# A change to a kernel

A Trainium2 kernel in Tile for eight cores. Each change is traced through the code before it is run; then its result is given, and at the end why.

## The inputs

From the reference program:

~~~python
kernel_name = 'mk_seq_postln_d1_jaxref_r4_5dc73c'
_drawn_inputs = setup_float32
def setup_float32(seed: int=0):
    np.random.seed(seed)
    _w = jnp.asarray
    def _L0_attn_setup():
        import jax, jax.numpy as jnp
        import numpy as np
        B, L, D = (8, 1024, 256)
        key = jax.random.key(0)
        k1, k2, k3, k4, k5 = jax.random.split(key, 5)
        s = 1.0 / np.sqrt(D)
        return {'x': jax.random.normal(k1, (B, L, D), dtype=jnp.float32), 'Wg': jax.random.uniform(k2, (1, D), dtype=jnp.float32, minval=-s, maxval=s), 'bg': jax.random.uniform(k3, (1,), dtype=jnp.float32, minval=-s, maxval=s), 'Wout': jax.random.uniform(k4, (D, D), dtype=jnp.float32, minval=-s, maxval=s), 'bout': jax.random.uniform(k5, (D,), dtype=jnp.float32, minval=-s, maxval=s)}
    _L0_attn_in = _L0_attn_setup()
    def _L0_ffn_setup():
        import jax, jax.numpy as jnp
        import numpy as np
        DIM = 256
        def _reference_tuple_inner(x, W_r, W_k, W_v, mu_r, mu_k):
            B, T, C = x.shape
            x_prev = jnp.concatenate([jnp.zeros((B, 1, C), x.dtype), x[:, :-1, :]], axis=1)
            xr = mu_r * x + (1.0 - mu_r) * x_prev
            xk = mu_k * x + (1.0 - mu_k) * x_prev
            r = jax.nn.sigmoid(jnp.einsum('btc,dc->btd', xr, W_r))
            k = jnp.einsum('btc,dc->btd', xk, W_k)
            k_act = jnp.square(jax.nn.relu(k))
            out = r * jnp.einsum('btc,dc->btd', k_act, W_v)
            new_state = x[:, -1, :]
            return (out, new_state)
        key = jax.random.key(0)
        ks = jax.random.split(key, 6)
        B, T, C = (8, 512, DIM)
        x = jax.random.normal(ks[0], (B, T, C), dtype=jnp.float32)
        s = 1.0 / np.sqrt(C)
        W_r = jax.random.uniform(ks[1], (C, C), jnp.float32, -s, s)
        W_k = jax.random.uniform(ks[2], (C, C), jnp.float32, -s, s)
        W_v = jax.random.uniform(ks[3], (C, C), jnp.float32, -s, s)
        mu_r = jax.random.uniform(ks[4], (C,), jnp.float32)
        mu_k = jax.random.uniform(ks[5], (C,), jnp.float32)
        return {'x': x, 'W_r': W_r, 'W_k': W_k, 'W_v': W_v, 'mu_r': mu_r, 'mu_k': mu_k}
    _L0_ffn_in = _L0_ffn_setup()
    _d = {'L0_attn_x': _L0_attn_in['x'], 'L0_attn_Wg': _L0_attn_in['Wg'], 'L0_attn_bg': _L0_attn_in['bg'], 'L0_attn_Wout': _L0_attn_in['Wout'], 'L0_attn_bout': _L0_attn_in['bout'], 'L0_ffn_W_r': _L0_ffn_in['W_r'], 'L0_ffn_W_k': _L0_ffn_in['W_k'], 'L0_ffn_W_v': _L0_ffn_in['W_v'], 'L0_ffn_mu_r': _L0_ffn_in['mu_r'], 'L0_ffn_mu_k': _L0_ffn_in['mu_k']}
    _x0 = _d['L0_attn_x']
    _d['L0_attn_x'] = jax.random.normal(jax.random.fold_in(jax.random.key(0), 1), (2, 2048, 256), dtype=_x0.dtype)
    del _x0
    return _d
def setup_float32(seed=0):
    import zlib
    import numpy as np
    out = dict(_drawn_inputs(seed))
    spreads = {}
    factors = {'L0_ffn_W_r': 3.084, 'L0_ffn_mu_r': 6.452}
    for name, (base, spread) in spreads.items():
        noise = np.random.default_rng([zlib.crc32(name.encode()), seed]).standard_normal(out[name].shape)
        drawn = base * np.exp(spread * noise) if base else spread * noise
        out[name] = jnp.asarray(drawn.astype(out[name].dtype))
    for name, factor in factors.items():
        out[name] = (out[name] * factor).astype(out[name].dtype)
    return out
def setup_inputs():
    return {k: jnp.asarray(v).astype(jnp.bfloat16) for k, v in setup_float32(0).items()}
~~~

## The kernel

This version passes the check below.

~~~python
from contextlib import ExitStack
from concourse import bass, mybir
from concourse.libnrt import (
    PhysicalAddress,
    get_dma_mask_from_physical,
    logical_to_physical_core_id,
)
from concourse.masks import make_identity
BF = mybir.dt.bfloat16
F32 = mybir.dt.float32
ACT = mybir.ActivationFunctionType
OP = mybir.AluOpType
POOL = mybir.EngineType.Pool
SP = mybir.EngineType.SP
NODE = 128
P = 128
T = 512
C = 256
NT = 4
EPS = 1e-5
N_WARM = 4
def input_shard_spec():
    return {"L0_attn_x": ("core_a", ("core_b", "hbm"), None)}
def _phys(node_id_4):
    return [logical_to_physical_core_id(lg, node_id_4, trn_type="TRN2") for lg in range(NODE)]
def _mask(src, dst, taken, n):
    free = get_dma_mask_from_physical(src, dst) & ~taken
    es = [e for e in range(16) if free >> e & 1][:n]
    assert len(es) == n
    return sum(1 << e for e in es)
def kernel(tc, ins, outs):
    nc = tc.nc
    x = ins["L0_attn_x"]
    out = outs[0]
    n_arms = NODE if _phys(0) == _phys(1) else 4 * NODE
    H = T // 2
    with ExitStack() as es:
        cst = es.enter_context(tc.sbuf_pool(name="cst", bufs=1))
        sb = es.enter_context(tc.sbuf_pool(name="sb", bufs=1))
        wk = es.enter_context(tc.sbuf_pool(name="wk", bufs=3))
        psy = es.enter_context(tc.psum_pool(name="psy", bufs=1))
        ps = es.enter_context(tc.psum_pool(name="ps", bufs=5))
        es.enter_context(
            tc.manual_schedule(
                engines={
                    mybir.EngineType.PE,
                    mybir.EngineType.Activation,
                    mybir.EngineType.DVE,
                    mybir.EngineType.Pool,
                }
            )
        )
        def bank(shape, dt, name):
            return ps.tile(shape, dt, name=name, tag="ps")
        rcvE = sb.tile([3, C], BF, name="rcvE")
        rcvP = sb.tile([3, 2], F32, name="rcvP")
        rcvX = sb.tile([1, C], BF, name="rcvX")
        dumE = sb.tile([1, 3, C], BF, name="dumE")
        dumP = sb.tile([3, 2], F32, name="dumP")
        dumX = sb.tile([1, C], BF, name="dumX")
        gat = [sb.tile([P, 8, C], BF, name=f"gat{j}") for j in range(NT)]
        o = [sb.tile([P, C], BF, name=f"o{j}") for j in range(NT)]
        xn = sb.tile([P, NT, C], BF, name="xn")
        xv = x[0].rearrange("(j p) c -> p j c", p=P)
        for i in range(2):
            nc.sync.dma_start(out=xn[:, 2 * i : 2 * i + 2, :], in_=xv[:, 2 * i : 2 * i + 2, :])
        wg = cst.tile([P, 2], BF, name="wg")
        bg = cst.tile([P, 1], BF, name="bg")
        wnat = {}
        mus = {}
        def load_w(k):
            w = cst.tile([P, 2, C], BF, name="n_" + k)
            nc.sync.dma_start(out=w[:], in_=ins[k].rearrange("(h p) c -> p h c", p=P))
            wnat[k] = w
        def load_mu(k):
            m = cst.tile([P, 2], BF, name="b_" + k)
            nc.sync.dma_start(out=m[:], in_=ins[k].rearrange("(h p) -> p h", p=P))
            mus[k] = m
        load_w("L0_attn_Wout")
        load_w("L0_ffn_W_k")
        bout = cst.tile([1, C], BF, name="bout")
        nc.sync.dma_start(out=bout[:], in_=ins["L0_attn_bout"][None, :])
        load_mu("L0_ffn_mu_k")
        load_mu("L0_ffn_mu_r")
        load_w("L0_ffn_W_r")
        load_w("L0_ffn_W_v")
        warm = cst.tile([P, T], BF, name="warm")
        nc.vector.memset(warm[:], 0.0)
        scr = cst.tile([P, 1], F32, name="scr")
        nc.scalar.activation(scr[:], warm[:, 0:1], ACT.Sigmoid)
        nc.gpsimd.dma_start(out=wg[:], in_=ins["L0_attn_Wg"][0].rearrange("(h p) -> p h", p=P))
        nc.gpsimd.dma_start(out=bg[:], in_=ins["L0_attn_bg"][None, :].broadcast_to([P, 1]))
        imp = cst.tile([P, H], BF, name="imp")
        nc.vector.memset(imp[:, P:H], 0.0)
        make_identity(nc, imp[:, 0:P])
        ident = imp[:, 0:P]
        nc.vector.memset(rcvE[:], 0.0)
        nc.vector.memset(rcvP[:], 1.0)
        nc.vector.memset(rcvX[:], 0.0)
        ones = cst.tile([1, P], BF, name="ones")
        nc.vector.memset(ones[:], 1.0)
        mhalf = cst.tile([P, 1], F32, name="mhalf")
        nc.vector.memset(mhalf[:], -0.5)
        wps = psy.tile([P, T], F32, name="wps")
        def warm_pe(n, w=T):
            for _ in range(n):
                nc.tensor.matmul(wps[:, 0:w], warm[:, 0:P], warm[:, 0:w], start=True, stop=True)
        warm_pe(N_WARM)
        with tc.collective(
            replica_groups=[list(range(8))],
            shared_outs=[t[:] for t in (rcvE, rcvP, rcvX, dumE, dumP, dumX, *gat)],
            sems=3 + NT,
        ) as cc:
            semE, semP, semX = cc.sems[0:3]
            semG = cc.sems[3:]
            def arms(engines):
                for arm in tc.SwitchCoreId(engines, n=n_arms):
                    phys = _phys(arm.node_id_4 & 1)
                    r = arm.logical % 8
                    yield phys, arm.logical - r, r
            def send(phys, src, dst, out_ap, in_ap, sem, mask):
                pa = PhysicalAddress.from_phys(phys[dst])
                cc.remote_dma(out_ap, in_ap, remote_sem=sem, pid=pa.pnc, routing_id=pa.rid, dma_engine_mask=mask)
            xT = sb.tile([P, 2, T], BF, name="xT")
            def x_transpose(t):
                pt = bank([P, 2, H], BF, f"pt{t}")
                for h in range(2):
                    for i in range(2):
                        nc.tensor.transpose(
                            pt[:, h, i * P : (i + 1) * P], xn[:, 2 * t + i, h * P : (h + 1) * P], ident
                        )
                return pt
            def x_evac(t, pt):
                nc.scalar.copy(xT[:, 0, t * H : (t + 1) * H], pt[:, 0, :])
                nc.vector.tensor_copy(xT[:, 1, t * H : (t + 1) * H], pt[:, 1, :])
            wgb = cst.tile([P, 2, P], BF, name="wgb")
            fbg = cst.tile([P, 2], F32, name="fbg")
            for h in range(2):
                nc.gpsimd.tensor_copy(wgb[:, h, :], wg[:, h : h + 1].broadcast_to([P, P]))
            nc.gpsimd.tensor_copy(fbg[:, 0:1], bg[:])
            nc.gpsimd.tensor_scalar(fbg[:, 1:2], bg[:], -1.0, None, OP.mult)
            pt0 = x_transpose(0)
            x_evac(0, pt0)
            pt1 = x_transpose(1)
            x_evac(1, pt1)
            def w_transpose(k):
                pt = bank([P, 2, C], BF, "wpt")
                for i in range(2):
                    for q in range(2):
                        nc.tensor.transpose(pt[:, i, q * P : (q + 1) * P], wnat[k][:, q, i * P : (i + 1) * P], ident)
                return pt
            zp = []
            def gate_mm(t):
                z = bank([P, H], F32, f"z{t}")
                for h in range(2):
                    nc.tensor.matmul(z[:], wgb[:, h, :], xT[:, h, t * H : (t + 1) * H], start=h == 0, stop=h == 1)
                zp.append(z)
            a = sb.tile([P, T], F32, name="a")
            def gate_act(t):
                nc.scalar.activation(a[:, t * H : (t + 1) * H], zp[t][:], ACT.Sigmoid, bias=fbg[:, 1:2], scale=-1.0)
            gate_mm(0)
            gate_act(0)
            wop = w_transpose("L0_attn_Wout")
            woT = cst.tile([P, 2, C], BF, name="woT")
            nc.vector.tensor_copy(woT[:], wop[:])
            gate_mm(1)
            zc = bank([P, NT], F32, "zc")
            for j in range(NT):
                for h in range(2):
                    nc.tensor.matmul(
                        zc[:, j : j + 1], xT[:, h, j * P : (j + 1) * P], wg[:, h : h + 1], start=h == 0, stop=h == 1
                    )
            gate_act(1)
            g = sb.tile([P, NT], F32, name="g")
            nc.scalar.activation(g[:], zc[:], ACT.Sigmoid, bias=fbg[:, 0:1])
            A = [sb.tile([P, H if j % 2 == 0 else P], BF, name=f"A{j}") for j in range(NT)]
            def decay(j):
                lo = j * P
                n = A[j].shape[1]
                nc.vector.tensor_tensor_scan(A[j][:], a[:, lo : lo + n], imp[:, 0:n], 0.0, OP.mult, OP.add)
            for j in range(NT):
                decay(j)
            yb = [psy.tile([P, 2, C], F32, name=f"y{i}") for i in range(2)]
            y = [yb[j // 2][:, j % 2, :] for j in range(NT)]
            def acc(j, lhsT, rhs, start=False):
                nc.tensor.matmul(y[j], lhsT, rhs, start=start, stop=True, skip_group_check=True)
            def dec(i, j):
                off = (j - i) * P
                return A[i][:, off : off + P]
            for j in range(NT):
                acc(j, ident, xn[:, j, :], start=j % 2 == 0)
            xw = sb.tile([P, NT, C], BF, name="xw")
            xps = []
            for i in range(2):
                xp = bank([P, 2, C], F32, "xp")
                for u in range(2):
                    j = 2 * i + u
                    for h in range(2):
                        nc.tensor.matmul(xp[:, u, :], xT[:, h, j * P : (j + 1) * P], woT[:, h, :], start=h == 0, stop=h == 1)
                    xps.append(xp[:, u, :])
                for u in range(2):
                    j = 2 * i + u
                    nc.scalar.mul(xw[:, j, :], xps[j], g[:, j : j + 1])
            sc = sb.tile([1, 2, 3], BF, name="sc")
            nc.gpsimd.tensor_copy(sc[:, 0, :], a[0:1, 0:1].broadcast_to([1, 3]))
            pa = sb.tile([1, 1], F32, name="pa")
            nc.gpsimd.tensor_tensor(pa[:], a[0:1, 0:1], a[0:1, H : H + 1], OP.mult)
            nc.gpsimd.tensor_tensor(
                sc[:, 1, :], pa[:].broadcast_to([1, 3]), A[0][0:1, H - 1 : H].broadcast_to([1, 3]), OP.mult
            )
            for j in range(NT):
                acc(j, ones[:], bout[:])
            wkp = w_transpose("L0_ffn_W_k")
            ewA = bank([1, C], F32, "ewA")
            nc.tensor.matmul(ewA[:], A[0][:, H - 1 : H], xw[:, 0, :], start=True, stop=False)
            nc.tensor.matmul(ewA[:], A[1][:, P - 1 : P], xw[:, 1, :], start=False, stop=True)
            payA = sb.tile([1, C], BF, name="payA")
            nc.vector.tensor_scalar(payA[:], ewA[:], a[0:1, H : H + 1], None, OP.mult)
            for j in (0, 1):
                for i in range(0, j + 1):
                    acc(j, dec(i, j), xw[:, i, :])
            bc = bank([3, T], F32, "bc")
            nc.tensor.matmul(bc[:, 0:H], sc[:, 0, :], A[0][0:1, :], start=True, stop=True)
            nc.tensor.matmul(bc[:, H:T], sc[:, 1, :], A[2][0:1, :], start=True, stop=True)
            pp = sb.tile([3, 1], F32, name="pp")
            nc.vector.tensor_copy(pp[:], bc[:, T - 1 : T])
            ew = bank([1, C], F32, "ew")
            nc.tensor.matmul(ew[:], A[2][:, H - 1 : H], xw[:, 2, :], start=True, stop=False)
            nc.tensor.matmul(ew[:], A[3][:, P - 1 : P], xw[:, 3, :], start=False, stop=False)
            nc.tensor.matmul(ew[:], A[2][0:1, H - 1 : H], payA[:], start=False, stop=True)
            payE = sb.tile([1, C], BF, name="payE")
            nc.scalar.copy(payE[:], ew[:])
            for j in (2, 3):
                acc(j, A[2][0:1, (j - 2) * P : (j - 1) * P], payA[:])
            for phys, base, r in arms([POOL]):
                s, me = r % 4, base + r
                b4 = base + r - s
                taken = 0
                for d in (1, 2):
                    dst = b4 + (s + d) % 4
                    m = _mask(phys[me], phys[dst], taken, 1)
                    taken |= m
                    tgt = rcvP if s + d < 4 else dumP
                    if d == 1:
                        send(phys, me, dst, tgt[1:3, 0:1], pp[0:2, :], semP, m)
                    else:
                        send(phys, me, dst, tgt[2:3, 1:2], pp[0:1, :], semP, m)
                for d in (1, 2, 3):
                    dst = b4 + (s + d) % 4
                    m = _mask(phys[me], phys[dst], taken, 1)
                    taken |= m
                    tgt = rcvE[d - 1 : d, :] if s + d < 4 else dumE[0:1, d - 1, :]
                    send(phys, me, dst, tgt, payE[:], semE, m)
            for j in (2, 3):
                for i in range(2, j + 1):
                    acc(j, dec(i, j), xw[:, i, :])
            wrp = w_transpose("L0_ffn_W_r")
            m12 = {}
            for mk in ("L0_ffn_mu_k", "L0_ffn_mu_r"):
                mc = cst.tile([P, 2], F32, name="mc_" + mk)
                md = cst.tile([P, 2], F32, name="md_" + mk)
                nc.gpsimd.tensor_copy(mc[:], mus[mk][:])
                nc.gpsimd.tensor_scalar(md[:], mc[:], -1.0, 1.0, OP.mult, OP.add)
                m12[mk] = (mc, md)
            wk1 = cst.tile([P, 2, C], BF, name="wk1")
            wk2 = cst.tile([P, 2, C], BF, name="wk2")
            wr1 = cst.tile([P, 2, C], BF, name="wr1")
            wr2 = cst.tile([P, 2, C], BF, name="wr2")
            wvT = cst.tile([P, 2, C], BF, name="wvT")
            for m, w in enumerate((wk1, wk2)):
                for i in range(2):
                    nc.vector.tensor_scalar(w[:, i, :], wkp[:, i, :], m12["L0_ffn_mu_k"][m][:, i : i + 1], None, OP.mult)
            for m, w in enumerate((wr1, wr2)):
                for i in range(2):
                    nc.scalar.mul(w[:, i, :], wrp[:, i, :], m12["L0_ffn_mu_r"][m][:, i : i + 1])
            wvp = w_transpose("L0_ffn_W_v")
            nc.scalar.copy(wvT[:], wvp[:])
            cc.wait_inc(semP, 2, acquire=[rcvP[:], dumP[:]])
            cAc = sb.tile([3, T], BF, name="cAc")
            nc.vector.tensor_scalar(cAc[:], bc[:], rcvP[:, 0:1], rcvP[:, 1:2], OP.mult, OP.mult)
            cc.wait_inc(semE, 3, acquire=[rcvE[:], dumE[:]])
            warm_pe(2)
            L = (0, 1, 3, 2)
            for j in L:
                acc(j, cAc[:, j * P : (j + 1) * P], rcvE[:])
            warm_pe(4)
            def stats(src):
                st = wk.tile([P, 6], F32, name="st")
                mv = wk.tile([P, 2], F32, name="mv")
                nc.vector.bn_stats(st[:], src)
                nc.vector.bn_aggr(mv[:], st[:])
                rs = wk.tile([P, 1], F32, name="rs")
                nc.vector.tensor_scalar(rs[:], mv[:, 1:2], EPS, None, OP.add)
                rq = wk.tile([P, 1], F32, name="rq")
                nc.gpsimd.tensor_tensor(rq[:], rs[:], mhalf[:], OP.pow)
                return mv, rq
            x1 = sb.tile([P, NT, C], BF, name="x1")
            x1T = sb.tile([P, 2, T + 2], BF, name="x1T")
            st1 = {}
            def bn1(j):
                st1[j] = stats(y[j])
            def norm1(j):
                mv, rs = st1[j]
                nm = wk.tile([P, 1], F32, name="nm")
                nc.vector.tensor_scalar(nm[:], mv[:, 0:1], rs[:], -1.0, OP.mult, OP.mult)
                nc.scalar.activation(x1[:, j, :], y[j], ACT.Identity, bias=nm[:], scale=rs[:])
            def tr1(j):
                pt = bank([P, 2, P], BF, "x1pt")
                for h in range(2):
                    nc.tensor.transpose(pt[:, h, :], x1[:, j, h * P : (h + 1) * P], ident)
                nc.scalar.copy(x1T[:, :, 2 + j * P : 2 + (j + 1) * P], pt[:])
            def send_x():
                for phys, base, r in arms([POOL]):
                    s, me = r % 4, base + r
                    dst = base + r - s + (s + 1) % 4
                    tgt = rcvX if s < 3 else dumX
                    send(phys, me, dst, tgt[:], x1[P - 1 : P, 3, :], semX, _mask(phys[me], phys[dst], 0, 1))
            def halo():
                cc.wait_inc(semX, 1, acquire=[rcvX[:], dumX[:]])
                hp = bank([P, 2], F32, "hp")
                for h in range(2):
                    nc.tensor.matmul(hp[:, h : h + 1], rcvX[:, h * P : (h + 1) * P], ones[:, 0:1], start=True, stop=True)
                nc.scalar.copy(x1T[:, :, 1:2], hp[:])
            kps, rps, kas, rgs, vps, st2, y2s = {}, {}, {}, {}, {}, {}, {}
            def mm_k(j):
                cur = [x1T[:, h, 2 + j * P : 2 + (j + 1) * P] for h in range(2)]
                prv = [x1T[:, h, 1 + j * P : 1 + (j + 1) * P] for h in range(2)]
                kp = bank([P, 2, P], F32, "kp")
                for q in range(2):
                    n = 0
                    for w, s_ in ((wk1, cur), (wk2, prv)):
                        for h in range(2):
                            nc.tensor.matmul(kp[:, q, :], w[:, h, q * P : (q + 1) * P], s_[h], start=n == 0, stop=n == 3)
                            n += 1
                rp = bank([P, C], F32, "rp")
                n = 0
                for w, s_ in ((wr1, cur), (wr2, prv)):
                    for h in range(2):
                        nc.tensor.matmul(rp[:], s_[h], w[:, h, :], start=n == 0, stop=n == 3)
                        n += 1
                kps[j], rps[j] = kp, rp
            def act_k(j):
                kr = wk.tile([P, 2, P], BF, name="kr")
                ka = wk.tile([P, 2, P], BF, name="ka")
                nc.scalar.activation(kr[:], kps[j][:], ACT.Relu)
                nc.scalar.activation(ka[:], kr[:], ACT.Square)
                rg = wk.tile([P, C], F32, name="rg")
                nc.scalar.activation(rg[:], rps[j][:], ACT.Sigmoid)
                kas[j], rgs[j] = ka, rg
            def mm_v(j):
                vp = bank([P, C], F32, "vp")
                for q in range(2):
                    nc.tensor.matmul(vp[:], kas[j][:, q, :], wvT[:, q, :], start=q == 0, stop=q == 1)
                vps[j] = vp
            def dve_y(j):
                rv = wk.tile([P, C], BF, name="rv")
                nc.vector.tensor_tensor(rv[:], vps[j][:], rgs[j][:], OP.mult)
                y2 = wk.tile([P, C], BF, name="y2")
                nc.vector.tensor_tensor(y2[:], rv[:], x1[:, j, :], OP.add)
                y2s[j] = y2
                st2[j] = stats(y2[:])
            def norm2(j):
                mv, rs = st2[j]
                nc.vector.tensor_scalar(o[j][:], y2s[j][:], mv[:, 0:1], rs[:], OP.subtract, OP.mult)
                for phys, base, r in arms([POOL]):
                    me = base + r
                    if r:
                        send(
                            phys, me, base, gat[j][:, r, :], o[j][:], semG[j],
                            get_dma_mask_from_physical(phys[me], phys[base]),
                        )
            bn1(0)
            bn1(1)
            norm1(0)
            tr1(0)
            bn1(3)
            norm1(1)
            tr1(1)
            bn1(2)
            norm1(3)
            mm_k(1)
            send_x()
            act_k(1)
            tr1(3)
            norm1(2)
            mm_v(1)
            tr1(2)
            dve_y(1)
            mm_k(2)
            act_k(2)
            norm2(1)
            mm_k(3)
            mm_v(2)
            dve_y(2)
            act_k(3)
            halo()
            norm2(2)
            mm_k(0)
            mm_v(3)
            dve_y(3)
            act_k(0)
            norm2(3)
            mm_v(0)
            dve_y(0)
            norm2(0)
            outv = out.rearrange("b (s j p) c -> j p (b s) c", s=4, j=NT, p=P)
            for phys, base, r in arms([POOL, SP]):
                if r == 0:
                    total = sum(get_dma_mask_from_physical(phys[base + q], phys[base]).bit_count() for q in range(1, 8))
                    for j in (1, 2, 3, 0):
                        nc.sync.dma_start(out=outv[j, :, 0, :], in_=o[j][:])
                        cc.wait_inc(semG[j], total, acquire=[gat[j][:]])
                        nc.sync.dma_start(out=outv[j, :, 1:8, :], in_=gat[j][:, 1:8, :])
~~~

## The check

Each version is built for the chip and then run in the instruction-level simulator with its race detector on. The run must end, and the outputs must be finite and agree with the reference within bounds. A version can fail by a data race, a semaphore race, a deadlock, NaN or inf, wrong values, a read of memory that it has not written, or a refusal by the build. The simulator fills memory that was never written with NaN and refuses most reads of bytes that still belong to an earlier tile. Tile gives a tile its slot at its first write; tiles of one tag take their slots in the order in which the code first writes them, while other ready work may be reordered; a deadlock over slots is found when the kernel is built.

## Change 1, to the kernel above

~~~diff
--- before.py
+++ after.py
@@ -37,9 +37,9 @@
     with ExitStack() as es:
         cst = es.enter_context(tc.sbuf_pool(name="cst", bufs=1))
         sb = es.enter_context(tc.sbuf_pool(name="sb", bufs=1))
-        wk = es.enter_context(tc.sbuf_pool(name="wk", bufs=3))
+        wk = es.enter_context(tc.sbuf_pool(name="wk", bufs=8))
         psy = es.enter_context(tc.psum_pool(name="psy", bufs=1))
-        ps = es.enter_context(tc.psum_pool(name="ps", bufs=5))
+        ps = es.enter_context(tc.psum_pool(name="ps", bufs=3))
         es.enter_context(
             tc.manual_schedule(
                 engines={
@@ -50,8 +50,10 @@
                 }
             )
         )
-        def bank(shape, dt, name):
-            return ps.tile(shape, dt, name=name, tag="ps")
+        def bank(shape, dt, name, at="r"):
+            if at == "r":
+                return ps.tile(shape, dt, name=name, tag="r")
+            return psy.tile(shape, dt, name=name, tag=at)
         rcvE = sb.tile([3, C], BF, name="rcvE")
         rcvP = sb.tile([3, 2], F32, name="rcvP")
         rcvX = sb.tile([1, C], BF, name="rcvX")
@@ -101,11 +103,11 @@
         nc.vector.memset(ones[:], 1.0)
         mhalf = cst.tile([P, 1], F32, name="mhalf")
         nc.vector.memset(mhalf[:], -0.5)
-        wps = psy.tile([P, T], F32, name="wps")
-        def warm_pe(n, w=T):
+        wps = bank([P, T], F32, "wps", "w")
+        def warm_pe(t, n, w=T):
             for _ in range(n):
-                nc.tensor.matmul(wps[:, 0:w], warm[:, 0:P], warm[:, 0:w], start=True, stop=True)
-        warm_pe(N_WARM)
+                nc.tensor.matmul(t[:, 0:w], warm[:, 0:P], warm[:, 0:w], start=True, stop=True)
+        warm_pe(wps, N_WARM)
         with tc.collective(
             replica_groups=[list(range(8))],
             shared_outs=[t[:] for t in (rcvE, rcvP, rcvX, dumE, dumP, dumX, *gat)],
@@ -122,85 +124,63 @@
                 pa = PhysicalAddress.from_phys(phys[dst])
                 cc.remote_dma(out_ap, in_ap, remote_sem=sem, pid=pa.pnc, routing_id=pa.rid, dma_engine_mask=mask)
             xT = sb.tile([P, 2, T], BF, name="xT")
-            def x_transpose(t):
-                pt = bank([P, 2, H], BF, f"pt{t}")
-                for h in range(2):
-                    for i in range(2):
-                        nc.tensor.transpose(
-                            pt[:, h, i * P : (i + 1) * P], xn[:, 2 * t + i, h * P : (h + 1) * P], ident
-                        )
-                return pt
-            def x_evac(t, pt):
-                nc.scalar.copy(xT[:, 0, t * H : (t + 1) * H], pt[:, 0, :])
-                nc.vector.tensor_copy(xT[:, 1, t * H : (t + 1) * H], pt[:, 1, :])
             wgb = cst.tile([P, 2, P], BF, name="wgb")
             fbg = cst.tile([P, 2], F32, name="fbg")
             for h in range(2):
                 nc.gpsimd.tensor_copy(wgb[:, h, :], wg[:, h : h + 1].broadcast_to([P, P]))
+            nc.gpsimd.tensor_scalar(fbg[:, 1:2], bg[:], -1.0, None, OP.mult)
             nc.gpsimd.tensor_copy(fbg[:, 0:1], bg[:])
-            nc.gpsimd.tensor_scalar(fbg[:, 1:2], bg[:], -1.0, None, OP.mult)
-            pt0 = x_transpose(0)
-            x_evac(0, pt0)
-            pt1 = x_transpose(1)
-            x_evac(1, pt1)
-            def w_transpose(k):
-                pt = bank([P, 2, C], BF, "wpt")
+            for t in range(2):
+                for h in range(2):
+                    pt = bank([P, H], BF, f"pt{t}{h}", f"y{2 * t + h}")
+                    for i in range(2):
+                        nc.tensor.transpose(pt[:, i * P : (i + 1) * P], xn[:, 2 * t + i, h * P : (h + 1) * P], ident)
+                    cp = nc.scalar.copy if h == 0 else nc.vector.tensor_copy
+                    cp(xT[:, h, t * H : (t + 1) * H], pt[:])
+            def w_transpose(k, at="r"):
+                pt = bank([P, 2, C], BF, "wpt" + k, at)
                 for i in range(2):
                     for q in range(2):
                         nc.tensor.transpose(pt[:, i, q * P : (q + 1) * P], wnat[k][:, q, i * P : (i + 1) * P], ident)
                 return pt
-            zp = []
-            def gate_mm(t):
-                z = bank([P, H], F32, f"z{t}")
-                for h in range(2):
-                    nc.tensor.matmul(z[:], wgb[:, h, :], xT[:, h, t * H : (t + 1) * H], start=h == 0, stop=h == 1)
-                zp.append(z)
-            a = sb.tile([P, T], F32, name="a")
-            def gate_act(t):
-                nc.scalar.activation(a[:, t * H : (t + 1) * H], zp[t][:], ACT.Sigmoid, bias=fbg[:, 1:2], scale=-1.0)
-            gate_mm(0)
-            gate_act(0)
             wop = w_transpose("L0_attn_Wout")
             woT = cst.tile([P, 2, C], BF, name="woT")
             nc.vector.tensor_copy(woT[:], wop[:])
-            gate_mm(1)
-            zc = bank([P, NT], F32, "zc")
+            a = sb.tile([P, T], F32, name="a")
+            for t in range(2):
+                z = bank([P, H], F32, f"z{t}")
+                for h in range(2):
+                    nc.tensor.matmul(z[:], wgb[:, h, :], xT[:, h, t * H : (t + 1) * H], start=h == 0, stop=h == 1)
+                nc.scalar.activation(a[:, t * H : (t + 1) * H], z[:], ACT.Sigmoid, bias=fbg[:, 1:2], scale=-1.0)
+            zc = bank([P, NT], F32, "zc", "w")
             for j in range(NT):
                 for h in range(2):
                     nc.tensor.matmul(
                         zc[:, j : j + 1], xT[:, h, j * P : (j + 1) * P], wg[:, h : h + 1], start=h == 0, stop=h == 1
                     )
-            gate_act(1)
             g = sb.tile([P, NT], F32, name="g")
             nc.scalar.activation(g[:], zc[:], ACT.Sigmoid, bias=fbg[:, 0:1])
             A = [sb.tile([P, H if j % 2 == 0 else P], BF, name=f"A{j}") for j in range(NT)]
-            def decay(j):
+            for j in range(NT):
                 lo = j * P
                 n = A[j].shape[1]
                 nc.vector.tensor_tensor_scan(A[j][:], a[:, lo : lo + n], imp[:, 0:n], 0.0, OP.mult, OP.add)
+            xw = sb.tile([P, NT, C], BF, name="xw")
             for j in range(NT):
-                decay(j)
-            yb = [psy.tile([P, 2, C], F32, name=f"y{i}") for i in range(2)]
-            y = [yb[j // 2][:, j % 2, :] for j in range(NT)]
+                xp = bank([P, C], F32, f"xp{j}", "r" if j < 3 else "w")
+                for h in range(2):
+                    nc.tensor.matmul(xp[:], xT[:, h, j * P : (j + 1) * P], woT[:, h, :], start=h == 0, stop=h == 1)
+                nc.scalar.mul(xw[:, j, :], xp[:], g[:, j : j + 1])
+            y = [bank([P, C], F32, f"y{j}", f"y{j}") for j in range(NT)]
             def acc(j, lhsT, rhs, start=False):
-                nc.tensor.matmul(y[j], lhsT, rhs, start=start, stop=True, skip_group_check=True)
+                nc.tensor.matmul(y[j][:], lhsT, rhs, start=start, stop=True, skip_group_check=True)
             def dec(i, j):
                 off = (j - i) * P
                 return A[i][:, off : off + P]
             for j in range(NT):
-                acc(j, ident, xn[:, j, :], start=j % 2 == 0)
-            xw = sb.tile([P, NT, C], BF, name="xw")
-            xps = []
-            for i in range(2):
-                xp = bank([P, 2, C], F32, "xp")
-                for u in range(2):
-                    j = 2 * i + u
-                    for h in range(2):
-                        nc.tensor.matmul(xp[:, u, :], xT[:, h, j * P : (j + 1) * P], woT[:, h, :], start=h == 0, stop=h == 1)
-                    xps.append(xp[:, u, :])
-                for u in range(2):
-                    j = 2 * i + u
-                    nc.scalar.mul(xw[:, j, :], xps[j], g[:, j : j + 1])
+                acc(j, ident, xn[:, j, :], start=True)
+            for j in range(NT):
+                acc(j, ones[:], bout[:])
             sc = sb.tile([1, 2, 3], BF, name="sc")
             nc.gpsimd.tensor_copy(sc[:, 0, :], a[0:1, 0:1].broadcast_to([1, 3]))
             pa = sb.tile([1, 1], F32, name="pa")
@@ -208,19 +188,23 @@
             nc.gpsimd.tensor_tensor(
                 sc[:, 1, :], pa[:].broadcast_to([1, 3]), A[0][0:1, H - 1 : H].broadcast_to([1, 3]), OP.mult
             )
-            for j in range(NT):
-                acc(j, ones[:], bout[:])
-            wkp = w_transpose("L0_ffn_W_k")
+            m12 = {}
+            for mk in ("L0_ffn_mu_k", "L0_ffn_mu_r"):
+                mc = cst.tile([P, 2], F32, name="mc_" + mk)
+                md = cst.tile([P, 2], F32, name="md_" + mk)
+                nc.gpsimd.tensor_copy(mc[:], mus[mk][:])
+                nc.gpsimd.tensor_scalar(md[:], mc[:], -1.0, 1.0, OP.mult, OP.add)
+                m12[mk] = (mc, md)
             ewA = bank([1, C], F32, "ewA")
             nc.tensor.matmul(ewA[:], A[0][:, H - 1 : H], xw[:, 0, :], start=True, stop=False)
             nc.tensor.matmul(ewA[:], A[1][:, P - 1 : P], xw[:, 1, :], start=False, stop=True)
             payA = sb.tile([1, C], BF, name="payA")
             nc.vector.tensor_scalar(payA[:], ewA[:], a[0:1, H : H + 1], None, OP.mult)
+            bc = bank([3, T], F32, "bc")
+            nc.tensor.matmul(bc[:, 0:H], sc[:, 0, :], A[0][0:1, :], start=True, stop=True)
             for j in (0, 1):
                 for i in range(0, j + 1):
                     acc(j, dec(i, j), xw[:, i, :])
-            bc = bank([3, T], F32, "bc")
-            nc.tensor.matmul(bc[:, 0:H], sc[:, 0, :], A[0][0:1, :], start=True, stop=True)
             nc.tensor.matmul(bc[:, H:T], sc[:, 1, :], A[2][0:1, :], start=True, stop=True)
             pp = sb.tile([3, 1], F32, name="pp")
             nc.vector.tensor_copy(pp[:], bc[:, T - 1 : T])
@@ -230,8 +214,6 @@
             nc.tensor.matmul(ew[:], A[2][0:1, H - 1 : H], payA[:], start=False, stop=True)
             payE = sb.tile([1, C], BF, name="payE")
             nc.scalar.copy(payE[:], ew[:])
-            for j in (2, 3):
-                acc(j, A[2][0:1, (j - 2) * P : (j - 1) * P], payA[:])
             for phys, base, r in arms([POOL]):
                 s, me = r % 4, base + r
                 b4 = base + r - s
@@ -252,58 +234,62 @@
                     tgt = rcvE[d - 1 : d, :] if s + d < 4 else dumE[0:1, d - 1, :]
                     send(phys, me, dst, tgt, payE[:], semE, m)
             for j in (2, 3):
+                acc(j, A[2][0:1, (j - 2) * P : (j - 1) * P], payA[:])
+            for j in (2, 3):
                 for i in range(2, j + 1):
                     acc(j, dec(i, j), xw[:, i, :])
+            wkp = w_transpose("L0_ffn_W_k", "w")
             wrp = w_transpose("L0_ffn_W_r")
-            m12 = {}
-            for mk in ("L0_ffn_mu_k", "L0_ffn_mu_r"):
-                mc = cst.tile([P, 2], F32, name="mc_" + mk)
-                md = cst.tile([P, 2], F32, name="md_" + mk)
-                nc.gpsimd.tensor_copy(mc[:], mus[mk][:])
-                nc.gpsimd.tensor_scalar(md[:], mc[:], -1.0, 1.0, OP.mult, OP.add)
-                m12[mk] = (mc, md)
+            wvp = w_transpose("L0_ffn_W_v")
             wk1 = cst.tile([P, 2, C], BF, name="wk1")
             wk2 = cst.tile([P, 2, C], BF, name="wk2")
             wr1 = cst.tile([P, 2, C], BF, name="wr1")
             wr2 = cst.tile([P, 2, C], BF, name="wr2")
             wvT = cst.tile([P, 2, C], BF, name="wvT")
-            for m, w in enumerate((wk1, wk2)):
-                for i in range(2):
-                    nc.vector.tensor_scalar(w[:, i, :], wkp[:, i, :], m12["L0_ffn_mu_k"][m][:, i : i + 1], None, OP.mult)
+            def evac_k(m, i):
+                w = (wk1, wk2)[m]
+                nc.vector.tensor_scalar(w[:, i, :], wkp[:, i, :], m12["L0_ffn_mu_k"][m][:, i : i + 1], None, OP.mult)
+            evac_k(0, 0)
+            evac_k(0, 1)
             for m, w in enumerate((wr1, wr2)):
                 for i in range(2):
                     nc.scalar.mul(w[:, i, :], wrp[:, i, :], m12["L0_ffn_mu_r"][m][:, i : i + 1])
-            wvp = w_transpose("L0_ffn_W_v")
             nc.scalar.copy(wvT[:], wvp[:])
             cc.wait_inc(semP, 2, acquire=[rcvP[:], dumP[:]])
             cAc = sb.tile([3, T], BF, name="cAc")
             nc.vector.tensor_scalar(cAc[:], bc[:], rcvP[:, 0:1], rcvP[:, 1:2], OP.mult, OP.mult)
+            evac_k(1, 0)
+            evac_k(1, 1)
             cc.wait_inc(semE, 3, acquire=[rcvE[:], dumE[:]])
-            warm_pe(2)
             L = (0, 1, 3, 2)
             for j in L:
                 acc(j, cAc[:, j * P : (j + 1) * P], rcvE[:])
-            warm_pe(4)
-            def stats(src):
+            wps2 = bank([P, T], F32, "wps2", "w")
+            warm_pe(wps2, 9)
+            def stat_a(src):
                 st = wk.tile([P, 6], F32, name="st")
+                nc.vector.bn_stats(st[:], src)
+                return st
+            def stat_b(st):
                 mv = wk.tile([P, 2], F32, name="mv")
-                nc.vector.bn_stats(st[:], src)
+                rs = wk.tile([P, 1], F32, name="rs")
                 nc.vector.bn_aggr(mv[:], st[:])
-                rs = wk.tile([P, 1], F32, name="rs")
-                nc.vector.tensor_scalar(rs[:], mv[:, 1:2], EPS, None, OP.add)
-                rq = wk.tile([P, 1], F32, name="rq")
-                nc.gpsimd.tensor_tensor(rq[:], rs[:], mhalf[:], OP.pow)
-                return mv, rq
+                ve = wk.tile([P, 1], F32, name="ve")
+                nc.gpsimd.tensor_scalar(ve[:], mv[:, 1:2], EPS, None, OP.add)
+                nc.gpsimd.tensor_tensor(rs[:], ve[:], mhalf[:], OP.pow)
+                return mv, rs
             x1 = sb.tile([P, NT, C], BF, name="x1")
             x1T = sb.tile([P, 2, T + 2], BF, name="x1T")
+            sa = {}
             st1 = {}
-            def bn1(j):
-                st1[j] = stats(y[j])
+            for j, k in ((0, None), (1, 0), (3, 1), (2, 3)):
+                sa[j] = stat_a(y[j][:])
+                if k is not None:
+                    st1[k] = stat_b(sa[k])
+            st1[2] = stat_b(sa[2])
             def norm1(j):
                 mv, rs = st1[j]
-                nm = wk.tile([P, 1], F32, name="nm")
-                nc.vector.tensor_scalar(nm[:], mv[:, 0:1], rs[:], -1.0, OP.mult, OP.mult)
-                nc.scalar.activation(x1[:, j, :], y[j], ACT.Identity, bias=nm[:], scale=rs[:])
+                nc.vector.tensor_scalar(x1[:, j, :], y[j][:], mv[:, 0:1], rs[:], OP.subtract, OP.mult)
             def tr1(j):
                 pt = bank([P, 2, P], BF, "x1pt")
                 for h in range(2):
@@ -322,33 +308,34 @@
                     nc.tensor.matmul(hp[:, h : h + 1], rcvX[:, h * P : (h + 1) * P], ones[:, 0:1], start=True, stop=True)
                 nc.scalar.copy(x1T[:, :, 1:2], hp[:])
             kps, rps, kas, rgs, vps, st2, y2s = {}, {}, {}, {}, {}, {}, {}
-            def mm_k(j):
-                cur = [x1T[:, h, 2 + j * P : 2 + (j + 1) * P] for h in range(2)]
-                prv = [x1T[:, h, 1 + j * P : 1 + (j + 1) * P] for h in range(2)]
-                kp = bank([P, 2, P], F32, "kp")
-                for q in range(2):
-                    n = 0
-                    for w, s_ in ((wk1, cur), (wk2, prv)):
+            where = {0: ("y0", "y1"), 1: ("y3", "y2"), 2: ("r", "r"), 3: ("y3", "y2")}
+            def mm_k(j, parts=(0, 1)):
+                srcs = [[x1T[:, h, 2 - p + j * P : 2 - p + (j + 1) * P] for h in range(2)] for p in range(2)]
+                if 0 in parts:
+                    kps[j] = bank([P, 2, P], F32, "kp", where[j][0])
+                    rps[j] = bank([P, C], F32, "rp", where[j][1])
+                def mm(out_, lhsT, rhs, first):
+                    nc.tensor.matmul(out_, lhsT, rhs, start=first, stop=True, skip_group_check=True)
+                for p in parts:
+                    for q in range(2):
                         for h in range(2):
-                            nc.tensor.matmul(kp[:, q, :], w[:, h, q * P : (q + 1) * P], s_[h], start=n == 0, stop=n == 3)
-                            n += 1
-                rp = bank([P, C], F32, "rp")
-                n = 0
-                for w, s_ in ((wr1, cur), (wr2, prv)):
+                            w = (wk1, wk2)[p]
+                            mm(kps[j][:, q, :], w[:, h, q * P : (q + 1) * P], srcs[p][h], p == 0 and q == 0 and h == 0)
+                for p in parts:
                     for h in range(2):
-                        nc.tensor.matmul(rp[:], s_[h], w[:, h, :], start=n == 0, stop=n == 3)
-                        n += 1
-                kps[j], rps[j] = kp, rp
+                        mm(rps[j][:], srcs[p][h], (wr1, wr2)[p][:, h, :], p == 0 and h == 0)
             def act_k(j):
                 kr = wk.tile([P, 2, P], BF, name="kr")
                 ka = wk.tile([P, 2, P], BF, name="ka")
                 nc.scalar.activation(kr[:], kps[j][:], ACT.Relu)
                 nc.scalar.activation(ka[:], kr[:], ACT.Square)
+                kas[j] = ka
+            def act_r(j):
                 rg = wk.tile([P, C], F32, name="rg")
                 nc.scalar.activation(rg[:], rps[j][:], ACT.Sigmoid)
-                kas[j], rgs[j] = ka, rg
+                rgs[j] = rg
             def mm_v(j):
-                vp = bank([P, C], F32, "vp")
+                vp = bank([P, C], F32, "vp", "w")
                 for q in range(2):
                     nc.tensor.matmul(vp[:], kas[j][:, q, :], wvT[:, q, :], start=q == 0, stop=q == 1)
                 vps[j] = vp
@@ -358,10 +345,11 @@
                 y2 = wk.tile([P, C], BF, name="y2")
                 nc.vector.tensor_tensor(y2[:], rv[:], x1[:, j, :], OP.add)
                 y2s[j] = y2
-                st2[j] = stats(y2[:])
-            def norm2(j):
+                st2[j] = stat_b(stat_a(y2[:]))
+            def norm2(j, eng):
                 mv, rs = st2[j]
-                nc.vector.tensor_scalar(o[j][:], y2s[j][:], mv[:, 0:1], rs[:], OP.subtract, OP.mult)
+                eng.tensor_scalar(o[j][:], y2s[j][:], mv[:, 0:1], rs[:], OP.subtract, OP.mult)
+            def send_o(j):
                 for phys, base, r in arms([POOL]):
                     me = base + r
                     if r:
@@ -369,40 +357,45 @@
                             phys, me, base, gat[j][:, r, :], o[j][:], semG[j],
                             get_dma_mask_from_physical(phys[me], phys[base]),
                         )
-            bn1(0)
-            bn1(1)
             norm1(0)
             tr1(0)
-            bn1(3)
             norm1(1)
             tr1(1)
-            bn1(2)
             norm1(3)
-            mm_k(1)
             send_x()
-            act_k(1)
+            mm_k(0, (0,))
             tr1(3)
             norm1(2)
+            mm_k(1)
+            tr1(2)
+            act_k(1)
+            act_r(1)
+            mm_k(2)
             mm_v(1)
-            tr1(2)
+            act_k(2)
+            act_r(2)
             dve_y(1)
-            mm_k(2)
-            act_k(2)
-            norm2(1)
             mm_k(3)
             mm_v(2)
+            halo()
+            norm2(1, nc.vector)
+            send_o(1)
+            act_k(3)
+            act_r(3)
             dve_y(2)
-            act_k(3)
-            halo()
-            norm2(2)
-            mm_k(0)
+            mm_k(0, (1,))
             mm_v(3)
+            act_k(0)
+            act_r(0)
+            norm2(2, nc.vector)
+            send_o(2)
             dve_y(3)
-            act_k(0)
-            norm2(3)
             mm_v(0)
+            norm2(3, nc.vector)
+            send_o(3)
             dve_y(0)
-            norm2(0)
+            norm2(0, nc.vector)
+            send_o(0)
             outv = out.rearrange("b (s j p) c -> j p (b s) c", s=4, j=NT, p=P)
             for phys, base, r in arms([POOL, SP]):
                 if r == 0:
~~~

### Trace

1. Hunks in order.
 - Pools: `wk` goes from 3 to 8 slots, `ps` from 5 to 3. `bank` takes `at`: tag `r` in `ps`, or a named tag in `psy`.
 - `wps` moves to tag `w`; `warm_pe` takes a tile.
 - x transposes become four [P, H] bf16 tiles in `y0`..`y3`; the gate code is flattened; `zc` goes to `w`.
 - `xp0`..`xp2` go in `r`, `xp3` in `w`; each `y[j]` has its own bank, each started with `start=True`.
 - `m12` moves earlier; `bc`'s first half moves before the `acc` of blocks 0 and 1; `payA`'s `acc` moves after the sends.
 - `wkp` goes to `w`, `wrp` and `wvp` to `r`; the `wk2` evacuation moves after `cAc`; `wps2` is added in `w`.
 - `stats` splits into `stat_a` and `stat_b`, with the EPS add on gpsimd; `norm1` moves from scalar to vector.
 - `mm_k` has `parts`, a `where` table and one `start` per bank; `act_r` and `send_o` are split out; the tail is reordered.

2. PSUM total. `psy` has tags `w`, `y0`, `y1`, `y2`, `y3` at one slot each: 5 banks. `ps` has tag `r` with `bufs=3`: 3 banks. The sum is 8, exactly the 8 banks of 2 KiB that the Trainium skill's PSUM page gives. Largest tiles: `wps`, `wps2` and `bc`, 512 × 4 = 2048 bytes, one bank each. It fits.

3. SBUF growth. Large `wk` tiles per slot: `kr` 512, `ka` 512, `rg` 1024, `rv` 512, `y2` 512 bytes, 3072 × 8 = 24 KiB; the small statistics add about 1 KiB. `gat` is 16 KiB and the other tiles are a few KiB at most. Far below 208 KiB.

4. Does tag `r` with three slots ever need a slot whose last reader stands later in the code? First writes: `wop`, `z0`, `z1`, `xp0`, `xp1`, `xp2`, `ewA`, `bc`, `ew`, `wrp`, `wvp`, four `x1pt`, `kp2`, `rp2`, `hp`. `wop` ends at `woT`; each `z` ends at its sigmoid; each `xp` at its `nc.scalar.mul`. `ewA` ends at `payA`. `bc` lives until `cAc`. `ew` ends at `payE`, before `wrp`. At `wvp` the live set is `bc`, `wrp`, `wvp`: three of three. All three end before `tr1(0)`. If slots instead rotated strictly, `wvp` would wait for `cAc`, which needs semP, `bc` and `wkp`'s earlier DVE work, all issued before `wvp` or on other engines; no loop either.

5. The tail of `r`. Each `x1pt` is copied by scalar inside `tr1`. `kp2` and `rp2` are written after `tr1(2)`, and read by `act_k(2)` and `act_r(2)` before `halo()`, so `hp` finds slots. Closed.

6. Tag `w`: `wps`, `zc`, `xp3`, `wkp`, `wps2`, `vp` for 1, 2, 3, 0. `wps` has only PE writes. `zc` ends at `g`, before `xp3`; `xp3` ends at `mul` for j=3, before `wkp`. `wkp` must survive until `evac_k(1, 1)`, which precedes `wps2`. `wps2` is never read, so it ends at its ninth matmul. Then `mm_v(1)`, `dve_y(1)`, `mm_v(2)`, `dve_y(2)`, `mm_v(3)`, `dve_y(3)`, `mm_v(0)`: each reader precedes the next writer.

7. Tags `y0`..`y3`. The `pt` tiles end at the copies into `xT`, before `acc(j, ident, ...)`. `kp` for 0 takes `y0` and `rp` takes `y1` in `mm_k(0, (0,))`, after `norm1(0)` and `norm1(1)`, the last readers. `mm_k(1)` takes `y3` and `y2` after `norm1(3)` and `norm1(2)`; all statistics stand earlier still. `mm_k(3)` takes `y3` and `y2` after `act_k(1)` and `act_r(1)`. Every wait points backwards in the code, so four engines in written order cannot cycle over these slots.

8. Accumulation bits. In `y`, each block opens its own bank with `start=True` and every later `acc` adds. In `kp`, only p=0, q=0, h=0 starts. Does q=1 then add stale `y3` data? The PSUM page states that `first_mm` clears the bits of the whole 2 KiB bank on the quadrants written, and a matmul without it overwrites where the bit is clear. The output is 128 partitions, so q=1, h=0 overwrites and h=1 adds. `rp` starts at p=0, h=0 over all 256 columns. No stale value enters.

9. Split block 0. `mm_k(0, (0,))` fills `kp0` and `rp0` with the current-row products; `mm_k(0, (1,))` comes later with no start, since `p == 0` is false. Between them PE writes `r`, `w`, `y3` and `y2`, never `y0` or `y1`. No start clears those bits, so part 1 adds to part 0.

10. `bc` has `start=True` in both halves, with `acc` into `y0` and `y1` between. The second start clears bits but not data, and nothing adds to the first half afterwards. `pp` reads column 511 after both.

11. Token indices. `srcs` uses `2 - p + j * P`: for p=0, j=1 columns 130..257; for p=1, 129..256. Column 129 is block 0's last, from `tr1(0)`, ahead of `mm_k(1)`. For j=2, column 257 comes from `tr1(1)`; for j=3, column 385 from `tr1(2)`, ahead of `mm_k(3)`. For j=0, p=1 starts at column 1, written by `halo()` before `mm_k(0, (1,))`. Part 0 reads 2..129 only. No unwritten column is read.

12. Statistics. The loop runs j = 0, 1, 3, 2 with `stat_b` for 0, 1, 3, then 2 after it: four entries in `st1`. `mv`, `rs` and `ve` are taken 4 + 4 = 8 times, equal to `bufs=8`, so no slot is even reused. `ve` reads `mv` in SBUF on gpsimd; no PSUM operand reaches that engine. Value: (var + EPS)^-0.5, as before.

13. `norm1` on vector: one PSUM tensor input and two fp32 [P, 1] scalars in SBUF, bf16 to SBUF. The VectorE page asks that two such scalars share a dtype; they do. (y − mean)·rs equals the old scale and bias form.

14. Bank conflicts. Scalar reads `pt00` in `y0` while vector reads `pt01` in `y1`: now separate banks. `mm_k(0, (0,))` writes `y0` and `y1` while vector may read `y3` or `y2`: disjoint. Same-bank pairs are ordered by tile dependencies.

15. Names. `m12` is filled before `evac_k` is called; `a` before `sc`; `wgb` and `fbg` before `z`. `wk2` is complete before the first `mm_k`. `cAc` writes before its `acc`.

16. Semaphores. Counts stay 2 for semP, 3 for semE, 1 for semX. Every core reaches `send_x()` before `halo()`, and no send before it waits on semX. `send_x` reads `x1` block 3 after `norm1(3)`. `send_o(j)` follows `norm2(j)`, and nothing rewrites `o[j]`. The four sends per core match the `semG` totals.

17. Weighing. No fault stands. The riskiest access is the non-start write of `kp[:, 1, :]` into a reused bank, closed by `p == 0 and q == 0 and h == 0` clearing the whole bank first; next is the three-of-three peak in `r`, closed by `payE` being read out before `wrp`. The forecast is a pass.

Verdict before the run: it passes the check (chance of passing: 88 in 100).

### Result

The version passed the check.

## Why change 1 passed

A near version deadlocked:

~~~text
concourse.bass_interp.DeadlockException: Deadlock detected!
Tile mv_2931 (needed by I-2933, InstBNStatsAggregate from kernel.py::276) is waiting for a slot of tag 'mv' (without tag= or offset=, a tile's tag is its name) of pool 'wk' (bufs=3); all of that tag's slots are held by mv_2909, mv_2917, mv_2925.
If the tiles on a line above must be live at the same time, raise bufs= for their tag or give some of them another tag.
Core 0, ins I-2935, InstTensorScalarPtr from kernel.py::278 deadlocked waiting for instruction I-2933, InstBNStatsAggregate from kernel.py::276 to complete in instruction I-2935
[cut]
~~~

From that version to this one:

~~~diff
--- before.py
+++ after.py
@@ -38,5 +38,5 @@
         cst = es.enter_context(tc.sbuf_pool(name="cst", bufs=1))
         sb = es.enter_context(tc.sbuf_pool(name="sb", bufs=1))
-        wk = es.enter_context(tc.sbuf_pool(name="wk", bufs=3))
+        wk = es.enter_context(tc.sbuf_pool(name="wk", bufs=8))
         psy = es.enter_context(tc.psum_pool(name="psy", bufs=1))
         ps = es.enter_context(tc.psum_pool(name="ps", bufs=3))
~~~

The riskiest place is the statistics loop. `for j, k in ((0, None), (1, 0), (3, 1), (2, 3)):` runs `stat_b` for blocks 0, 1 and 3, and `st1[2] = stat_b(sa[2])` follows. All four `mv` tiles are taken before `norm1(0)`, the first line that reads `mv[:, 0:1]` and `rs[:]` for the normalisation. `norm1` now runs on `nc.vector`, and DVE is among the engines of `tc.manual_schedule`, so its queue keeps the written order and `norm1(0)` stands behind the fourth `bn_aggr`.

With `bufs=3` that fourth `bn_aggr` waits for a slot which only a later instruction of the same queue can free. The message says this: `mv_2931`, needed by I-2933, waits for tag `mv` of pool `wk` (bufs=3), held by `mv_2909`, `mv_2917` and `mv_2925`, likely blocks 0, 1 and 3. I-2935, likely the EPS add of `stat_b`, waits behind I-2933.

`bufs=8` is the only differing line. It covers the four live tiles; `mv` is taken 4 + 4 = 8 times in all, so no slot is reused. The rule, from the code and the message, is that a tag needs as many slots as tiles live at once. The kernel before the change kept at most two: `norm1(0)` came before `bn1(3)`, and `norm1(1)` before `bn1(2)`. The near deadlock yields no program for a chip.

The trace in hindsight. The forecast was right. Step 12 decided it: `mv` is taken 4 + 4 = 8 times against `bufs=8`. It did not say that four are live before `norm1(0)`, the fact that breaks three slots, and step 17 named PSUM accesses as riskiest instead. Step 16 is false in "The four sends per core": `send_o` sends only under `if r:`, so seven of the eight cores send four each and core 0 none; the total sums the seven senders' masks. The other counts recompute: 8 banks, 3072 × 8 = 24 KiB, columns 129, 257 and 385. The result settles for the simulator the open doubts on slots in `r` and `w` and on the reused `y` banks.

To carry over. When a change groups several statistics calls ahead of the instructions that read their results on an in-order, manually scheduled engine, count the result tiles of each tag live at the last call and compare that with the pool's `bufs`.
